# A change to a kernel

A Trainium2 kernel in raw Bass. Each change is traced through the code before it is run; then its result is given, and at the end why.

## The inputs

From the reference program:

~~~python
kernel_name = 'mk_sandwich_d2_jaxref_r4_47f5c3'
~~~

The reference program's inputs, by name, type and shape:

~~~text
L0_attn_x: float32 [8, 1024, 256]
L0_attn_W_qkv: float32 [256, 768]
L0_attn_b_qkv: float32 [768]
L0_attn_W_proj: float32 [256, 256]
L0_attn_b_proj: float32 [256]
L0_ffn_weight: float32 [256, 256]
L0_ffn_disha: float32 [64, 256]
L1_attn_ln1_g: float32 [256]
L1_attn_ln1_b: float32 [256]
L1_attn_Wq: float32 [256, 1024]
L1_attn_Wk: float32 [256, 1024]
L1_attn_Wv: float32 [256, 1024]
L1_attn_Wo: float32 [1024, 256]
L1_attn_ln2_g: float32 [256]
L1_attn_ln2_b: float32 [256]
L1_attn_Wf1: float32 [256, 1024]
L1_attn_Wf2: float32 [1024, 256]
L1_ffn_Wg: float32 [256, 8]
L1_ffn_W1: float32 [8, 256, 1024]
L1_ffn_b1: float32 [8, 1024]
L1_ffn_W2: float32 [8, 1024, 256]
L1_ffn_b2: float32 [8, 256]
~~~

## The kernel

This version passes the check below. Parts that the changes do not touch are left out, as marked.

~~~python
from contextlib import ExitStack
import concourse.bass as bass
from concourse import mybir
F32 = mybir.dt.float32
BF16 = mybir.dt.bfloat16
F32R = mybir.dt.float32r
I32 = mybir.dt.int32
U32 = mybir.dt.uint32
ALU = mybir.AluOpType
ACT = mybir.ActivationFunctionType
AX = mybir.AxisListType
P = 128
B, T, D = 8, 1024, 256
N = B * T
CD = D // P
TT = T // P
SPLIT = 4097.0
HALF = 512
# ... lines 19 to 24 stand in the diff
KTERM = (0, 0, 0, 1, 1, 2)
KS = DH0 * len(QTERM)
KM = KS + 3
H1, DH1 = 16, 64
E1 = H1 * DH1
DF = 1024
MF = DF // P
G4 = 4
SUP = T // (G4 * P)
DV = DH1 + 1
E, HE = 8, 1024
# ... lines 36 to 38 left out
class Ring:
    def __init__(self, sem, name, slots, units):
# ... lines 41 to 44 left out
        self.evacuated = [sem(f"{name}_evacuated{s}") for s in range(slots)]
    def slot(self, u):
        return u % self.slots
    def wait_free(self, eng, b, u):
        eng.wait_ge(self.evacuated[u % self.slots], b * self.per + self.start + u // self.slots)
    def wait_full(self, eng, b, u):
        eng.wait_ge(self.full[u % self.slots], b * self.per + u // self.slots + 1)
    def wait_evacuated(self, eng, b, u):
        eng.wait_ge(self.evacuated[u % self.slots], b * self.per + self.start + u // self.slots + 1)
    def wait_evacuated_before(self, eng, b, u):
        eng.wait_ge(self.evacuated[u % self.slots], b * self.per + u // self.slots + 2)
    def begin(self, eng):
        for s in self.evacuated:
            eng.sem_inc(s, self.start)
class Chain:
    def __init__(self, sem, name, per):
        self.sem, self.per, self.at = sem(name), per, 0
# ... lines 62 to 76 left out
def build(nc, x, W_qkv, b_qkv, W_proj, b_proj, weight, disha, g1, be1, Wq, Wk, Wv, Wo, g2, be2,
          Wf1, Wf2, Wg, W1, b1, W2, b2, out):
    x_rows = x.rearrange("b t d -> (b t) d")
    out_rows = out.rearrange("b t d -> (b t) d")
    x2_dram = nc.dram_tensor("x2_scratch", (N, D), F32).ap()
    x3_dram = nc.dram_tensor("x3_scratch", (N, D), F32).ap()
    xf_dram = nc.dram_tensor("xf_scratch", (N, D), F32).ap()
    rows_dram = nc.dram_tensor("expert_rows_scratch", (SLOTS, D), F32).ap()
    y_dram = nc.dram_tensor("expert_out_scratch", (SLOTS + P, D), F32).ap()
    with ExitStack() as whole:
        def sb(name, shape, dt=F32):
            return whole.enter_context(nc.sbuf_tensor(name, shape, dt))
        ident = sb("ident", [P, P])
        logits = sb("logits", [P, N // P, E])
        minus_half = sb("minus_half", [P, TT])
# ... lines 92 to 98 stand in the diff
        with ExitStack() as ctx:
            w1 = ctx.enter_context(nc.sbuf_tensor("w_first", [P, N // P], F32))
            w2 = ctx.enter_context(nc.sbuf_tensor("w_second", [P, N // P], F32))
            from1 = ctx.enter_context(nc.sbuf_tensor("from_first", [P, N // P], I32))
            from2 = ctx.enter_context(nc.sbuf_tensor("from_second", [P, N // P], I32))
            routing(nc, logits, xf_dram, rows_dram, w1, w2, from1, from2)
            experts(nc, ident, rows_dram, W1, b1, W2, b2, y_dram)
            combine(nc, minus_half, y_dram, x3_dram, w1, w2, from1, from2, out_rows)
def constants(nc, ident, ident_bf, minus_half):
    with ExitStack() as ctx:
        made = ctx.enter_context(nc.semaphore("c_made"))
        with nc.Block() as block:
            @block.gpsimd
            def _(pool):
                nc.gpsimd.memset(ident[:, :], 0.0).then_inc(made, 1)
                nc.gpsimd.memset(ident_bf[:, :], 0.0).then_inc(made, 1)
                nc.gpsimd.memset(minus_half[:, :], -0.5).then_inc(made, 1)
                pool.wait_ge(made, 3)
                for m in (ident, ident_bf):
                    nc.gpsimd.affine_select(out=m[:, :], in_=m[:, :], compare_op=ALU.not_equal,
                                            fill=1.0, base=0, pattern=[[-1, P]],
                                            channel_multiplier=1).then_inc(made, 1)
                pool.wait_ge(made, 5)
class LayerNorm:
    def __init__(self, nc, ctx, sem, name, n, calls, minus_half, on_act=False):
        self.nc, self.n, self.calls, self.minus_half = nc, n, calls, minus_half
# ... lines 125 to 140 left out
    def summed(self, dve, b, call, chain):
        nc = self.nc
        st = [self.stats[:, :, k] for k in range(6)]
        nc.vector.tensor_tensor(st[0], st[1], st[4], ALU.add)
        nc.vector.tensor_tensor(st[3], st[1], st[4], ALU.subtract)
        chain.link(dve, b, nc.vector.tensor_tensor(st[2], st[2], st[5], ALU.add))
# ... lines 147 to 149 left out
        chain.link(dve, b, nc.vector.tensor_scalar(st[4], st[2], 1.0 / D, EPS, ALU.mult, ALU.add))
        nc.vector.tensor_tensor(self.ve[:, :], st[1], st[4], ALU.add).then_inc(self.var_ready, 1)
    def sum_first(self, dve, b, chain):
        nc, st = self.nc, [self.stats[:, :, k] for k in range(6)]
        chain.wait(dve, b)
        nc.vector.tensor_tensor(st[0], st[1], st[4], ALU.add)
        nc.vector.tensor_tensor(st[3], st[1], st[4], ALU.subtract)
        chain.mark(nc.vector.tensor_tensor(st[2], st[2], st[5], ALU.add))
    def sum_second(self, dve, b, chain):
# ... lines 159 to 163 left out
        chain.mark(nc.vector.tensor_scalar(st[4], st[2], 1.0 / D, EPS, ALU.mult, ALU.add))
    def sum_third(self, dve, b, chain):
        st = [self.stats[:, :, k] for k in range(6)]
        chain.wait(dve, b)
        self.nc.vector.tensor_tensor(self.ve[:, :], st[1], st[4], ALU.add).then_inc(self.var_ready, 1)
    def power(self, pool, b, call):
        pool.wait_ge(self.var_ready, b * self.calls + call + 1)
        self.nc.gpsimd.tensor_tensor(self.rstd[:, :], self.ve[:, :], self.minus_half[:, 0:self.n],
                                     ALU.pow).then_inc(self.rstd_ready, 1)
        if self.on_act:
            pool.wait_ge(self.rstd_ready, b * (2 * self.calls) + 2 * call + 1)
            self.nc.gpsimd.tensor_tensor(self.shift[:, :], self.mean[:, :], self.rstd[:, :],
                                         ALU.mult).then_inc(self.rstd_ready, 1)
    def wait_power(self, eng, b, call):
        per = 2 if self.on_act else 1
        eng.wait_ge(self.rstd_ready, b * (per * self.calls) + per * (call + 1))
    def apply(self, j, out, in_):
        if self.on_act:
            return self.nc.scalar.activation(out, in_, ACT.Identity, bias=self.shift[:, j:j + 1],
# ... lines 183 to 189 stand in the diff
    HB = H0 // 8
    DV0 = DH0 + 1
    QPART = (0, 1, 0)
    KPART = (0, 0, 1)
    KQ = DH0 * len(QPART)
    KX = KQ + 2
    SEGS = [(i, 0, i * P) for i in range(4)] + [(i, 1, max(i * P, HALF)) for i in range(TT)]
    NSEG = len(SEGS)
    NK = HG * NSEG
    PIECES = [(3, 0, 512), (2, 0, 384), (1, 0, 256), (0, 0, 128), (4, 0, 512), (6, 512, 896),
              (5, 512, 768), (4, 512, 640), (5, 0, 512), (6, 0, 512), (7, 0, 512), (7, 512, 1024)]
    LM = 16
    STACK = 16 * 2 * 2 * len(QPART)
    with ExitStack() as ctx:
        def sb(name, shape, dt=F32):
            return ctx.enter_context(nc.sbuf_tensor(name, shape, dt))
        def sem(name):
            return ctx.enter_context(nc.semaphore(name))
        psum_r = ctx.enter_context(nc.psum_tensor("a_scores", [P, 3, 2, HALF], F32))
        psum_o = ctx.enter_context(nc.psum_tensor("a_out", [P, HALF], F32))
        psum_g = ctx.enter_context(nc.psum_tensor("a_general", [P, HALF], F32))
        w_qkv = sb("w_qkv", [P, CD, 3 * D])
        w_proj = sb("w_proj", [P, CD, D])
        w_ffn = sb("w_ffn", [P, CD, D])
# ... lines 214 to 222 stand in the diff
        y = sb("y_att", [P, TT, D])
        yT = sb("yT", [P, CD, T])
        xnT = sb("xnT", [P, CD, T])
        qk_f = sb("qk_f", [P, 2, HALF])
        one = sb("one", [P, 1])
        parts = sb("parts", [P, 2, 2, T], F32R)
        q_st = sb("q_st", [P, PAIRS, T], F32R)
        k_st = sb("k_st", [P, PAIRS, T], F32R)
        v_new = sb("v_new", [P, TT, D])
        v_aug = sb("v_aug", [P, TT, H0 * DV0 + 32 - DV0])
        mx = sb("mx", [P, 2, 2, 2, TT])
        mxb = sb("mxb", [P, 2, 2, 2, TT // 2])
        nm_hi = sb("nm_hi", [32, P], F32R)
        nm_lo = sb("nm_lo", [32, P], F32R)
        probs = sb("probs", [P, 3, 4, HALF])
        oT = sb("oT", [P, 2, HALF])
        rden = sb("rden", [P, 4, 4, 1])
# ... lines 240 to 246 stand in the diff
        w_raw = x_res[:, :, :].rearrange("p j d -> p (j d)")[:, 0:CD * 2 * D].rearrange(
            "p (c n) -> p c n", c=CD)
        weight_sb, disha_sb = att[:, 0:CD, :], att[:, CD, :]
        with nc.Block() as block:
            @block.sync
            def _(sp):
                sp.dma_start(x_in[:, :, :], x_rows[0:T, :].rearrange("(j p) d -> p j d", p=P)
                             ).then_inc(x_loaded, 16)
                w_view = W_qkv.rearrange("(c p) n -> p c n", p=P)
                sp.dma_start(w_raw, w_view[:, :, 0:2 * D]).then_inc(load, 16)
                sp.dma_start(w_qkv[:, :, 2 * D:3 * D], w_view[:, :, 2 * D:3 * D]).then_inc(load, 16)
                sp.dma_start(weight_sb, weight.rearrange("(c p) n -> p c n", p=P)).then_inc(load, 16)
                for a in range(2):
                    sp.dma_start(att[64 * a:64 * a + 64, CD, :], disha).then_inc(load, 16)
                sp.dma_start(bias_v[:, :], b_qkv[2 * D:3 * D].partition_broadcast(P)).then_inc(load, 16)
                sp.dma_start(bias_p[:, :], b_proj.partition_broadcast(P)).then_inc(load, 16)
                sp.dma_start(w_proj[:, :, :], W_proj.rearrange("(c p) n -> p c n", p=P)
                             ).then_inc(load, 16)
                for n in range(2 * HB):
                    for g in range(2):
                        for h2 in range(2):
                            at = n * P + g * 64
                            src = b_qkv[at:at + 64].rearrange("(r h d) -> h d r", h=2, d=DH0)[h2]
# ... lines 270 to 282 stand in the diff
                nc.vector.memset(v_aug[:, :, :], 0.0).then_inc(filled, 1)
                nc.vector.memset(zero[:, :], 0.0).then_inc(filled, 1)
                nc.vector.memset(one[:, :], 1.0).then_inc(filled, 1)
                dve.wait_ge(filled, 1)
                heads = v_aug[:, :, 0:H0 * DV0].rearrange("p j (h d) -> p j h d", d=DV0)
                nc.vector.memset(heads[:, :, :, DH0:DV0], 1.0).then_inc(filled, 1)
                dve.wait_ge(load, 16 * (8 + 8 * HB))
                nc.vector.tensor_scalar(bias_qk[:, 0:HB], bias_qk[:, 0:HB], SCALE, None,
                                        ALU.mult).then_inc(filled, 1)
                for c in range(CD):
                    for g in range(2 * 2 * HB):
                        cols = slice(g * 64, (g + 1) * 64)
                        nc.vector.tensor_copy(
                            w_qkv[:, c, cols].rearrange("p (h d r) -> p r h d", h=2, d=DH0),
                            w_raw[:, c, cols].rearrange("p (r h d) -> p r h d", h=2, d=DH0)
                            ).then_inc(filled, 1)
                dve.wait_ge(turned, 1)
                for c in range(CD):
                    nc.vector.tensor_tensor(w_ffn[:, c, :], psum_r[:, 0, c, 0:D], disha_sb,
                                            ALU.add).then_inc(filled, 1)
# ... lines 303 to 312 stand in the diff
                    rows = slice(64 * h2 + 32, 64 * h2 + 64)
                    nc.gpsimd.memset(k_st[rows, :, :].bitcast(F32), 1.0).then_inc(made, 1)
                    pool.wait_ge(made, 3 + h2)
            @block.tensor
            def _(pe):
                pe.wait_ge(load, 16 * (8 + 8 * HB))
                for c in range(CD):
                    for o in range(CD):
                        last = nc.tensor.transpose(psum_r[:, 0, c, o * P:(o + 1) * P],
                                                   weight_sb[:, o, c * P:(c + 1) * P], ident[:, :])
                last.then_inc(turned, 1)
# ... lines 324 to 372 left out
        R = Ring(sem, "a_scores", 3, PER_R)
        pv_done = sem("a_probs_used")
        attended = sem("a_attended_out")
        mx_ready = sem("a_maxima_ready")
        nm_split = sem("a_minus_max_split")
        nm_placed = [sem(f"a_minus_max_placed{i}") for i in range(2)]
        stacked = [sem(f"a_stacked{hg}") for hg in range(HG)]
        split_hi, split_done = sem("a_split_high"), sem("a_split_done")
        head_norm = sem("a_head_norm_applied")
        tail_norm = sem("a_second_norm_applied")
        applied = sem("a_tail_norm_applied")
        x1_ready, x2_ready = sem("a_x1_ready"), sem("a_x2_ready")
# ... lines 385 to 390 stand in the diff
        CUT = [n for n in range(NSEG) if SEGS[n][2] == SEGS[n][0] * P]
        def cuts(k):
            return k // NSEG * len(CUT) + CUT.index(k % NSEG) + 1
        chain_h = Chain(sem, "a_head_chain", 3)
        chain_t = Chain(sem, "a_tail_chain", 3 * 3)
        ln_h = LayerNorm(nc, ctx, sem, "a_ln_head", TT, 1, minus_half, on_act=True)
        ln_t = LayerNorm(nc, ctx, sem, "a_ln_tail", TT, 3, minus_half, on_act=True)
        PV0 = 3
        def turns(eng, turn, before, after):
            before()
            turn(0, GU_FIRST, RU_TURN, True, False)
# ... lines 402 to 405 left out
        with nc.Block() as block:
            @block.sync
            def _(sp):
                G.begin(sp)
                R.begin(sp)
                sp.sem_inc(pv_done, PV0)
                sp.sem_inc(attended, 1)
                sp.sem_inc(split_done, 2)
                sp.sem_inc(x2_ready, 1)
                xv, x2v = batch_view(x_rows), batch_view(x2_dram)
# ... lines 416 to 481 left out
            def _(pe):
                def four_turned(src, of, c):
                    for j in range(4):
                        last = nc.tensor.transpose(psum_g[:, j * P:(j + 1) * P], of(src, j, c),
                                                   ident[:, :])
# ... lines 487 to 497 left out
                def unit(b, r, U, what):
# ... lines 499 to 519 left out
                    elif name == "N":
                        par = i % 2
                        last = nc.tensor.matmul(psum_g[0:32, 0:P],
                                                mx[:, par, :, :, :].rearrange("p h r j -> p (h r j)"),
                                                ident[:, :], start=True, stop=True)
                    elif name == "QK":
                        m, qk, half = i // 4, i // 2 % 2, i % 2
                        for c in range(CD):
                            last = nc.tensor.matmul(psum_g[:, :],
                                                    w_qkv[:, c, qk * D + m * P:qk * D + (m + 1) * P],
                                                    xnT[:, c, half * HALF:(half + 1) * HALF],
                                                    start=(c == 0), stop=(c == CD - 1))
                    elif name == "V":
                        last = two_tiles(i, xnT, w_qkv[:, :, 2 * D:3 * D])
                    elif name == "P":
                        last = two_tiles(i, yT, w_proj)
# ... lines 536 to 548 stand in the diff
                    if mk % NSEG == 0 and pair == 0:
                        pe.wait_ge(stacked[hg], (b + 1) * STACK)
                    R.wait_free(pe, r, u)
                    for h2 in range(2):
                        rows = slice(64 * h2, 64 * h2 + KQ)
# ... lines 554 to 563 stand in the diff
                    u, w = U["S", k, pair], (half + 1) * HALF - q0
                    if k % NSEG == 0 and pair == 0:
                        pe.wait_ge(nm_placed[hg % 2], (b * 2 + hg // 2 + 1) * 64)
                    R.wait_free(pe, b, u)
                    for h2 in range(2):
                        rows = slice(64 * h2, 64 * h2 + KX)
                        last = nc.tensor.matmul(psum_r[:, R.slot(u), h2, 0:w],
                                                k_st[rows, 2 * hg + pair, i * P:(i + 1) * P],
                                                q_st[rows, 2 * hg + pair, q0:q0 + w], start=True,
                                                stop=True)
                    last.then_inc(R.full[R.slot(u)], 1)
                def values(b, U, k):
                    hg, (i, half, q0) = k // NSEG, SEGS[k % NSEG]
                    w = (half + 1) * HALF - q0
# ... lines 578 to 586 left out
                    for h4 in range(4):
                        h = hg * 4 + h4
                        last = nc.tensor.matmul(
                            psum_o[32 * h4:32 * h4 + 32, q0 - half * HALF:HALF],
                            v_aug[:, i, h * DV0:h * DV0 + 32], probs[:, k % 3, h4, 0:w],
                            start=(i == 0), stop=True, skip_group_check=True)
# ... lines 593 to 629 left out
            def _(act):
                def take(b, r, U, what):
# ... lines 632 to 640 left out
                    else:
                        G.wait_full(act, r, U[what])
                        if name == "T1":
                            last = nc.scalar.copy(xnT[:, c, half * HALF:(half + 1) * HALF], psum_g[:, :])
                        elif name in ("YT", "T2"):
                            last = nc.scalar.copy(yT[:, c, half * HALF:(half + 1) * HALF], psum_g[:, :])
# ... lines 647 to 649 left out
                    last.then_inc(G.evacuated[0], 1)
                def exponentials(b, RU, k, pair):
                    i, half, q0 = SEGS[k % NSEG]
                    w, u = (half + 1) * HALF - q0, RU["S", k, pair]
# ... lines 654 to 656 left out
                    nc.scalar.activation(probs[:, k % 3, 2 * pair:2 * pair + 2, 0:w],
                                         psum_r[:, R.slot(u), :, 0:w],
                                         ACT.Exp).then_inc(R.evacuated[R.slot(u)], 1)
# ... lines 660 to 702 left out
            def _(pool):
                ones = one[:, :].broadcast_to([P, HALF])
                heads = v_aug[:, :, 0:H0 * DV0].rearrange("p j (h d) -> p j h d", d=DV0)
                def split(b, r, U, i, first=False):
                    m, qk, half = i // 4, i // 2 % 2, i % 2
                    cols = slice(half * HALF, (half + 1) * HALF)
# ... lines 709 to 713 left out
                    nc.gpsimd.tensor_tensor(parts[:, qk, 0, cols], f, ones, ALU.mult
                                            ).then_inc(split_hi, 1)
                    pool.wait_ge(split_hi, b * 8 + i + 1)
                    nc.gpsimd.tensor_tensor(parts[:, qk, 1, cols], f, parts[:, qk, 0, cols].bitcast(F32),
# ... lines 718 to 725 left out
                def add(b, i, call):
                    pool.wait_ge(applied, b * 8 + 4 * call + i + 1)
                    nc.gpsimd.tensor_tensor(x_res[:, 2 * i:2 * i + 2, :], x_res[:, 2 * i:2 * i + 2, :],
                                            att[:, 2 * i:2 * i + 2, :], ALU.add
                                            ).then_inc(x2_ready if call else x1_ready, 1)
                def cut(b, RU, k):
                    for pair in range(2):
                        R.wait_evacuated(pool, b, RU["S", k, pair])
                    pool.sem_inc(cut_begun, 1)
                    p = probs[:, k % 3, :, 0:P]
                    nc.gpsimd.affine_select(out=p, in_=p, compare_op=ALU.is_ge, fill=0.0, base=0,
                                            pattern=[[0, 4], [1, P]],
# ... lines 738 to 741 left out
                def turn(b, U, RU, with_head, with_tail):
                    for k in range(NK):
# ... lines 744 to 757 left out
                        if with_tail and k in FIRST_ADDS:
                            if k == 16:
                                pool.wait_ge(res_loaded, b * 16)
                            add(b - 1, FIRST_ADDS[k], 0)
                        if with_tail and k in LAST_ADDS:
                            add(b - 1, LAST_ADDS[k], 1)
# ... lines 764 to 774 left out
                def after(b):
                    ln_t.power(pool, b, 0)
                    pool.wait_ge(res_loaded, b * 16 + 16)
                    for i in range(4):
                        add(b, i, 0)
                    ln_t.power(pool, b, 1)
                    ln_t.power(pool, b, 2)
                    for i in range(4):
                        add(b, i, 1)
                turns(pool, turn, before, after)
            @block.vector
            def _(dve):
                def reduce(b, r, U, mk, pair):
                    hg, (j, k0, k1) = mk // NSEG % HG, PIECES[mk % NSEG]
                    u, w, par = U["M", mk, pair], k1 - k0, mk // NSEG % 2
# ... lines 790 to 798 stand in the diff
                    nc.vector.tensor_tensor(out, out, mxb[:, hg % 2, :, :, :].rearrange(
                        "p h r j -> p (h r) j"), ALU.max).then_inc(mx_ready, 1)
                def minus(b, hg, r, u, before=None):
                    G.wait_full(dve, r, u)
                    if before is not None:
                        dve.wait_ge(nm_placed[(hg + 1) % 2], before * 64)
                    nc.vector.tensor_scalar(nm_hi[:, :], psum_g[0:32, 0:P], -1.0, None,
                                            ALU.mult).then_inc(nm_split, 1)
                    dve.wait_ge(nm_split, b * HG + hg + 1)
                    nc.vector.scalar_tensor_tensor(out=nm_lo[:, :], in0=psum_g[0:32, 0:P], scalar=-1.0,
                                                   in1=nm_hi[:, :].bitcast(F32), op0=ALU.mult,
                                                   op1=ALU.subtract).then_inc(G.evacuated[0], 1)
# ... lines 811 to 817 left out
                def divide(b, r, u, v):
# ... lines 819 to 822 left out
                    nc.vector.tensor_tensor(out.rearrange("p j (h d) -> p j h d", h=4), o[:, :, :, 0:DH0],
                                            rden[:, :, :, :].broadcast_to([P, 4, 4, DH0]), ALU.mult
                                            ).then_inc(G.evacuated[0], 1)
                def with_bias(r, u, out, bias):
                    G.wait_full(dve, r, u)
                    nc.vector.tensor_tensor(
                        out, psum_g[:, :].rearrange("p (j n) -> p j n", j=2),
                        bias[:, :].rearrange("p (a n) -> p a n", a=1).broadcast_to([P, 2, D]),
                        ALU.add).then_inc(G.evacuated[0], 1)
# ... lines 832 to 850 left out
                        G.wait_evacuated(dve, r, U["P", tiles[-1] // 2])
# ... lines 852 to 933 left out
def linear_layer(nc, ident, minus_half, x2_dram, g1, be1, Wq, Wk, Wv, Wo, g2, be2, Wf1, Wf2, Wg,
                 x3_dram, xf_dram, logits):
    NP = H1 // 2
# ... lines 937 to 962 left out
    with ExitStack() as ctx:
        def sb(name, shape, dt=F32):
            return ctx.enter_context(nc.sbuf_tensor(name, shape, dt))
        def sem(name):
            return ctx.enter_context(nc.semaphore(name))
        R = 3
        psum_g = ctx.enter_context(nc.psum_tensor("l_general", [P, R, HALF], F32))
        psum_a = ctx.enter_context(nc.psum_tensor("l_scores", [P, 2, HALF], F32))
        psum_n = ctx.enter_context(nc.psum_tensor("l_num", [P, 2, HALF], F32))
        psum_u = ctx.enter_context(nc.psum_tensor("l_update", [P, HALF], F32))
# ... lines 973 to 982 left out
        nT1 = {part: sb(f"l_nT1_{part}", [P, CD, HALF], F32R) for part in ("hi", "lo")}
        nT2 = sb("l_nT2", [P, CD, HALF])
        qT = sb("l_qT", [P, NP, HALF])
        kT = sb("l_kT", [P, NP, HALF])
# ... lines 987 to 992 left out
        oT = sb("l_oT", [P, ME, HALF])
        hT = qT
        ex = o[:, :, :].rearrange("p s (a n) -> p (s a) n", n=HALF)
# ... lines 996 to 999 left out
        made = sem("l_mask_made")
# ... lines 1001 to 1005 left out
        def part_of(part, n):
            return w_qkv[part][:, n, :, :].rearrange("p c (a k) -> p (c a) k", k=HALF)
        with nc.Block() as block:
            @block.gpsimd
            def _(pool):
                nc.gpsimd.memset(keep[:, :], 1.0).then_inc(made, 1)
                pool.wait_ge(made, 1)
                nc.gpsimd.affine_select(out=keep[:, :], in_=keep[:, :], compare_op=ALU.is_ge,
                                        fill=0.0, base=0, pattern=[[1, P]],
                                        channel_multiplier=-1).then_inc(made, 1)
                nc.gpsimd.memset(state[:, :, :], 0.0).then_inc(made, 1)
                pool.wait_ge(made, 3)
# ... lines 1018 to 1044 left out
        ln1 = LayerNorm(nc, ctx, sem, "l_ln1", G4, 2, minus_half, on_act=True)
        ln2 = LayerNorm(nc, ctx, sem, "l_ln2", G4, 1, minus_half)
        ln3 = LayerNorm(nc, ctx, sem, "l_ln3", G4, 2, minus_half)
# ... lines 1048 to 1057 left out
        with nc.Block() as block:
            @block.sync
            def _(sp):
                for ring in (G, A, NUM, UP):
                    ring.begin(sp)
                sp.sem_inc(cleared, 1)
# ... lines 1064 to 1072 left out
                for dst, w in ((wo, Wo), (wf1, Wf1), (wf2, Wf2), (wg, Wg)):
                    sp.dma_start(dst[:, :, :], w.rearrange("(c p) n -> p c n", p=P)).then_inc(load, 16)
# ... lines 1075 to 1092 left out
            def _(pe):
                def turn(g, u0, norm):
                    for c in range(CD):
                        u = u0 + c
                        G.wait_free(pe, g, u)
                        for j in range(G4):
                            last = nc.tensor.transpose(psum_g[:, G.slot(u), j * P:(j + 1) * P],
                                                       norm[:, j, c * P:(c + 1) * P], ident[:, :])
                        last.then_inc(G.full[G.slot(u)], 1)
                def by_feature(g, u, w, cols, nT):
                    G.wait_free(pe, g, u)
                    for c in range(CD):
                        last = nc.tensor.matmul(psum_g[:, G.slot(u), :], w[:, c, cols], nT[:, c, :],
# ... lines 1106 to 1116 left out
                def score(g, d):
                    j = d // 2
                    cols = slice(j * P, (j + 1) * P)
                    for h2 in range(2):
                        A.wait_free(pe, g, 2 * d + h2)
                    for i in range(4):
                        for h2 in range(2):
                            p, rows = d % 2 * 4 + i, slice(64 * h2, 64 * h2 + 64)
                            last = nc.tensor.matmul(psum_a[:, h2, i * P:(i + 1) * P],
                                                    kT[rows, p, cols], qT[rows, p, cols],
# ... lines 1127 to 1129 left out
                def turn_o(g, U, j):
                    NUM.wait_evacuated(pe, g, j * NG + NG - 1)
                    for half in range(2):
                        u = U["O"] + 2 * j + half
                        G.wait_free(pe, g, u)
                        for m in range(4):
                            last = nc.tensor.transpose(psum_g[:, G.slot(u), m * P:(m + 1) * P],
                                                       o[:, j % 2, (4 * half + m) * P:(4 * half + m + 1) * P],
                                                       ident[:, :])
# ... lines 1139 to 1149 left out
                def next_v(r, g, U):
                    pe.wait_ge(lo_ready, CD * g + CD)
                    for j in range(G4):
                        for half in range(2):
                            u = U["V"] + 2 * j + half
                            G.wait_free(pe, r, u)
                            split_product(psum_g[:, G.slot(u), :],
                                          lambda a, c: nT1[a][:, c, j * P:(j + 1) * P],
                                          lambda b, c: w_qkv[b][:, 0, c, half * HALF:(half + 1) * HALF]
# ... lines 1159 to 1173 left out
                def group(g, b, s, U, first, last_group):
                    for i in range(NQK):
                        u, cols = U["QK"] + i, slice(i % NP * P, (i % NP + 1) * P)
                        G.wait_free(pe, g, u)
                        split_product(psum_g[:, G.slot(u), :],
                                      lambda a, c: w_qkv[a][:, 1 + i // NP, c, cols],
# ... lines 1180 to 1185 left out
                    for j in range(G4):
                        for half in range(2):
                            u = U["KT"] + 2 * j + half
                            G.wait_free(pe, g, u)
                            for m in range(4):
                                last = nc.tensor.transpose(psum_g[:, G.slot(u), m * P:(m + 1) * P],
                                                           kT[:, 4 * half + m, j * P:(j + 1) * P],
                                                           ident[:, :])
# ... lines 1194 to 1200 left out
                    for n in range(NCH):
# ... lines 1202 to 1208 left out
                        for p2 in range(2):
                            p = 2 * g4 + p2
                            nc.tensor.matmul(psum_n[:, NUM.slot(n), p2 * 2 * DV:(p2 + 1) * 2 * DV],
                                             qT[:, p, j * P:(j + 1) * P], state[:, p, :],
                                             start=True, stop=False, skip_group_check=True)
                            for h2 in range(2):
                                h4 = 2 * p2 + h2
                                last = nc.tensor.matmul(
                                    psum_n[:, NUM.slot(n), h4 * DV:(h4 + 1) * DV],
                                    scores[:, d % 2, h2, p % 4, :], v_aug[:, j, 4 * g4 + h4, :],
                                    start=False, stop=True, skip_group_check=True)
# ... lines 1220 to 1243 left out
                    for m in range(MF):
                        by_feature(g, U["F1"] + m, wf1, slice(m * P, (m + 1) * P), nT2)
# ... lines 1246 to 1260 left out
            def _(act):
                def turned(r, u0, nT, n):
                    for c in range(CD):
# ... lines 1264 to 1271 left out
                        ins.then_inc(G.evacuated[G.slot(u)], 1)
                def first_norms(g, s, call, stored=None):
                    src, dst, ready = ((x2[:, s, :, :], a3[:, s, :, :], a3_ready),
# ... lines 1275 to 1278 left out
                    for j in range(G4):
                        last = ln1.apply(j, dst[:, j, :], src[:, j, :])
                    last.then_inc(ready, 1)
                def next_v(r, U):
                    for i in range(8):
# ... lines 1284 to 1286 left out
                        nc.scalar.copy(v_aug[:, j, 8 * half:8 * half + 8, 0:DH1],
                                       psum_g[:, G.slot(u), :].rearrange("p (h d) -> p h d", d=DH1)
                                       ).then_inc(G.evacuated[G.slot(u)], 1)
                def group(g, b, s, U, first, last_group):
# ... lines 1291 to 1300 left out
                    for i in range(8):
# ... lines 1302 to 1304 left out
                        nc.scalar.copy(kt[:, j, half * HALF:(half + 1) * HALF],
                                       psum_g[:, G.slot(u), :]).then_inc(G.evacuated[G.slot(u)], 1)
                    for i in range(8):
# ... lines 1308 to 1312 left out
                        nc.scalar.copy(oT[:, 4 * half:4 * half + 4, j * P:(j + 1) * P],
                                       psum_g[:, G.slot(u), :].rearrange("p (m q) -> p m q", m=4)
                                       ).then_inc(G.evacuated[G.slot(u)], 1)
# ... lines 1316 to 1319 left out
                    for m in range(MF):
                        u = U["F1"] + m
                        G.wait_full(act, g, u)
                        nc.scalar.activation(hT[:, m, :], psum_g[:, G.slot(u), :],
                                             ACT.Gelu).then_inc(G.evacuated[G.slot(u)], 1)
# ... lines 1325 to 1332 left out
            def _(pool):
# ... lines 1334 to 1339 left out
                def last_norms(g, s):
                    ln3.power(pool, g, 0)
                    pool.wait_ge(a3_normed, g + 1)
                    nc.gpsimd.tensor_tensor(x2[:, s, :, :], x2[:, s, :, :], a3[:, s, :, :],
                                            ALU.add).then_inc(x3_ready, 1)
# ... lines 1345 to 1368 left out
            def _(dve):
# ... lines 1370 to 1408 left out
                def keep_logits(r, g, U):
                    for i in range(2):
                        u = U["L"] + i
                        G.wait_full(dve, r, u)
                        dst = logits[:, bass.ds(g * G4 + 2 * i, 2), :]
                        nc.vector.tensor_copy(dst, psum_g[:, G.slot(u), 0:2 * E].rearrange(
                            "p (j e) -> p j e", j=2)).then_inc(G.evacuated[G.slot(u)], 1)
                def mask_scores(g, d):
                    for h2 in range(2):
                        A.wait_full(dve, g, 2 * d + h2)
                        nc.vector.tensor_tensor(
# ... lines 1420 to 1422 left out
                            ALU.mult).then_inc(A.evacuated[h2], 1)
                def add_a3(g, s, u0):
                    for i in range(2):
                        G.wait_full(dve, g, u0 + i)
                        nc.vector.tensor_tensor(a3[:, s, 2 * i:2 * i + 2, :],
# ... lines 1428 to 1430 left out
                                                ALU.add).then_inc(G.evacuated[G.slot(u0 + i)], 1)
                    for i in range(2):
                        G.wait_evacuated(dve, g, u0 + i)
                def group(g, b, s, U, first, last_group):
                    for i in range(NQK):
# ... lines 1436 to 1438 left out
                        dst = (qT if i < NP else kT)[:, i % NP, :]
                        dve.wait_ge(ex_ready, g * NQK + i + 1)
                        nc.vector.scalar_tensor_tensor(
                            out=dst, in0=psum_g[:, G.slot(u), :], scalar=0.0,
                            in1=ex[:, i % 4, :], op0=ALU.max, op1=ALU.add
                            ).then_inc(G.evacuated[G.slot(u)], 1)
# ... lines 1445 to 1447 left out
                    for n in range(NCH):
# ... lines 1449 to 1459 left out
                        nc.vector.tensor_tensor(
# ... lines 1461 to 1464 left out
                            ALU.mult).then_inc(NUM.evacuated[NUM.slot(n)], 1)
# ... lines 1466 to 1468 left out
                        for h2 in range(2):
                            rows, cols = slice(64 * h2, 64 * h2 + 64), slice(h2 * DV, h2 * DV + DV)
                            st = state[rows, 2 * g4:2 * g4 + 2, cols]
                            last = nc.vector.tensor_tensor(st, st, up[rows, :, cols], ALU.add)
                        last.then_inc(UP.evacuated[0], 1)
# ... lines 1474 to 1504 left out
def routing(nc, logits, xf_dram, rows_dram, w1, w2, from1, from2):
    NT = N // P
    with ExitStack() as ctx:
        def sb(name, shape, dt=F32):
            return ctx.enter_context(nc.sbuf_tensor(name, shape, dt))
        def sem(name):
            return ctx.enter_context(nc.semaphore(name))
        psum = ctx.enter_context(nc.psum_tensor("r_psum", [P, 2, HALF], F32))
        before = sb("r_before", [P, P])
# ... lines 1514 to 1523 left out
        row = sb("r_row", [P, NT])
# ... lines 1525 to 1529 left out
        made = sem("r_made")
# ... lines 1531 to 1540 left out
        with nc.Block() as block:
            @block.gpsimd
            def _(pool):
                for e in range(E):
                    nc.gpsimd.memset(index[:, e:e + 1], float(e - E)).then_inc(made, 1)
                nc.gpsimd.memset(ones[:, :], 1.0).then_inc(made, 1)
                nc.gpsimd.memset(before[:, :], 1.0).then_inc(made, 1)
                pool.wait_ge(made, E + 2)
                nc.gpsimd.affine_select(out=before[:, :], in_=before[:, :], compare_op=ALU.is_ge,
                                        fill=0.0, base=-1, pattern=[[1, P]],
                                        channel_multiplier=-1).then_inc(made, 1)
                pool.wait_ge(made, E + 3)
# ... lines 1553 to 1574 left out
            def _(pe):
                pe.wait_ge(made, E + 3)
# ... lines 1577 to 1586 left out
            def _(dve):
# ... lines 1588 to 1593 left out
                dve.wait_ge(made, E)
                src = logits
                for k in range(2):
                    link(nc.vector.tensor_reduce(best[k][:, :], src[:, :, :], AX.X, ALU.max))
                    link(nc.vector.tensor_tensor(t0[:, :, :], src[:, :, :], spread(best[k]), ALU.is_equal))
                    link(nc.vector.tensor_tensor(t0[:, :, :], t0[:, :, :], idx, ALU.mult))
                    link(nc.vector.tensor_reduce(place[k][:, :], t0[:, :, :], AX.X, ALU.min))
                    link(nc.vector.tensor_tensor(picked[k][:, :, :], idx, spread(place[k]), ALU.is_equal))
                    if k == 0:
                        link(nc.vector.scalar_tensor_tensor(out=left[:, :, :], in0=picked[0][:, :, :],
                                                            scalar=NEG, in1=logits[:, :, :],
                                                            op0=ALU.mult, op1=ALU.add))
# ... lines 1606 to 1608 left out
                nc.vector.tensor_tensor(both[:, :, :], picked[0][:, :, :], picked[1][:, :, :],
                                        ALU.add).then_inc(picked_ready, 1)
# ... lines 1611 to 1616 left out
                while d < NT:
                    nc.vector.tensor_copy(count[1 - a][:, 0:d, :], count[a][:, 0:d, :])
                    link(nc.vector.tensor_tensor(count[1 - a][:, d:NT, :], count[a][:, d:NT, :],
                                                 count[a][:, 0:NT - d, :], ALU.add))
                    a, d = 1 - a, 2 * d
                link(nc.vector.tensor_tensor(count[a][:, :, :], count[a][:, :, :], within, ALU.add))
                dve.wait_ge(exp_ready, 1)
                link(nc.vector.tensor_scalar(gate[1][:, :], gap[:, :], 1.0, None, ALU.add))
                link(nc.vector.reciprocal(gate[0][:, :], gate[1][:, :]))
                link(nc.vector.tensor_tensor(gate[1][:, :], gate[0][:, :], gap[:, :], ALU.mult))
                for k, (w, source) in enumerate(((w1, from1), (w2, from2))):
                    link(nc.vector.tensor_tensor(t0[:, :, :], picked[k][:, :, :], count[a][:, :, :],
                                                 ALU.mult))
                    link(nc.vector.tensor_reduce(row[:, :], t0[:, :, :], AX.X, ALU.add))
                    link(nc.vector.tensor_scalar(kept[:, :], row[:, :], float(CAP), None, ALU.is_lt))
                    link(nc.vector.scalar_tensor_tensor(out=row[:, :], in0=place[k][:, :],
                                                        scalar=float(CT * P), in1=row[:, :],
                                                        op0=ALU.mult, op1=ALU.add))
                    link(nc.vector.tensor_tensor(row[:, :], row[:, :], kept[:, :], ALU.mult))
                    nc.vector.tensor_scalar(source[:, :], row[:, :], float(SLOTS), None, ALU.add)
                    ins = nc.vector.tensor_scalar(to[k][:, :], row[:, :], float(SLOTS), None, ALU.add)
                    link(ins)
                    link(nc.vector.tensor_tensor(w[:, :], gate[k][:, :], kept[:, :], ALU.mult))
                dve.sem_inc(to_ready, 1)
def experts(nc, ident, rows_dram, W1, b1, W2, b2, y_dram):
# ... lines 1642 to 1647 left out
    NW = 2 * CD * HE // HALF
# ... lines 1649 to 1666 left out
    with ExitStack() as ctx:
        def sb(name, shape, dt=F32):
            return ctx.enter_context(nc.sbuf_tensor(name, shape, dt))
        def sem(name):
            return ctx.enter_context(nc.semaphore(name))
        psum_t = ctx.enter_context(nc.psum_tensor("e_turned", [P, 2, HALF], F32))
        psum_h = ctx.enter_context(nc.psum_tensor("e_hidden", [P, 4, HALF], F32))
        psum_y = ctx.enter_context(nc.psum_tensor("e_out", [P, 2, HALF], F32))
        raw = sb("e_weights", [P, NW, HALF])
        w = {part: sb(f"e_weights_{part}", [P, 2, NW, HALF], F32R) for part in ("hi", "lo")}
        b1_sb = sb("e_b1", [P, 2, MH])
        b2_sb = sb("e_b2", [P, 2, D])
        rows = sb("e_rows", [P, 4, D])
        whole = sb("e_to_split", [P, TMP, HALF])
        rT = {part: sb(f"e_rT_{part}", [P, 2, CD, HALF], F32R) for part in ("hi", "lo")}
        hT = {part: sb(f"e_hT_{part}", [P, 2, MH, HALF], F32R) for part in ("hi", "lo")}
# ... lines 1683 to 1714 left out
        def of_expert(src, e, pattern, **sizes):
            return src[bass.ds(e, 1), :, :].rearrange(pattern, **sizes)
        with nc.Block() as block:
            @block.sync
            def _(sp):
                for ring in (TU, HU, YU):
                    ring.begin(sp)
                for s in y_stored:
                    sp.sem_inc(s, 16)
# ... lines 1724 to 1731 left out
                def turn(i, seq, more):
                    for q in range(NQ):
# ... lines 1734 to 1746 left out
                        sp.dma_start(rows[:, 0:n, :],
# ... lines 1748 to 1756 left out
            def _(pe):
                def turned(i, q):
                    n = GROUPS[q % NGR][1]
                    pe.wait_ge(rows_loaded, i * (16 * NQ) + 16 * q + 16)
                    for c in range(CD):
                        u = q * CD + c
                        TU.wait_free(pe, i, u)
                        for j in range(n):
                            last = nc.tensor.transpose(psum_t[:, c, j * P:(j + 1) * P],
                                                       rows[:, j, c * P:(c + 1) * P], ident[:, :])
# ... lines 1767 to 1809 left out
            def _(act):
# ... lines 1811 to 1820 left out
                def turn(i, seq, more):
                    for at, (kind, q, m, slot) in enumerate(with_slots(seq)):
# ... lines 1823 to 1843 left out
                        nc.scalar.activation(whole[:, slot, 0:n], h, ACT.Gelu_apprx_tanh, bias=bias
                                             ).then_inc(HU.evacuated[HU.slot(u)], 1)
# ... lines 1846 to 1853 left out
            def _(dve):
# ... lines 1855 to 1860 left out
                def low(i, seq, at, what):
# ... lines 1862 to 1869 left out
                    if kind == "T":
                        u = q * CD + m
                        dve.wait_ge(t_hi, i * (NQ * CD) + u + 1)
                        nc.vector.tensor_tensor(rT["lo"][:, q % 2, m, 0:n], psum_t[:, m, 0:n],
                                                rT["hi"][:, q % 2, m, 0:n].bitcast(F32),
                                                ALU.subtract).then_inc(TU.evacuated[m], 1)
# ... lines 1876 to 1880 left out
                def finish(i, q):
# ... lines 1882 to 1885 left out
                    for s in range(2):
                        j0, k = 2 * s, min(2, n - 2 * s)
                        YU.wait_full(dve, i, 2 * q + s)
                        nc.vector.tensor_tensor(
# ... lines 1890 to 1892 left out
                            ALU.add).then_inc(YU.evacuated[s], 1)
# ... lines 1894 to 1917 left out
def combine(nc, minus_half, y_dram, x3_dram, w1, w2, from1, from2, out_rows):
    XG = 4
    NG = N // P // XG
    R = 4
    with ExitStack() as ctx:
        def sb(name, shape, dt=F32):
            return ctx.enter_context(nc.sbuf_tensor(name, shape, dt))
        def sem(name):
            return ctx.enter_context(nc.semaphore(name))
# ... lines 1927 to 1934 left out
        ln = LayerNorm(nc, ctx, sem, "f_ln", XG, NG, minus_half)
        xv = x3_dram.rearrange("(g j p) d -> g p j d", p=P, j=XG)
        ov = out_rows.rearrange("(g j p) d -> g p j d", p=P, j=XG)
        with nc.Block() as block:
            @block.gpsimd
            def _(pool):
                def gather(g):
                    if g >= R:
                        pool.wait_ge(out_ready, g - R + 1)
                    for j in range(XG):
                        t = g * XG + j
                        for dst, idx in ((y1, from1), (y2, from2)):
                            nc.gpsimd.indirect_dma_start(
                                out=dst[:, g % R, j, :], out_offset=None, in_=y_dram,
# ... lines 1949 to 1970 left out
            def _(dve):
                for g in range(NG):
# ... lines 1973 to 1979 left out
                    for j in range(XG):
                        t = g * XG + j
                        last = nc.vector.scalar_tensor_tensor(
                            out=y1[:, r, j, :], in0=y2[:, r, j, :], scalar=w2[:, t:t + 1],
                            in1=y1[:, r, j, :], op0=ALU.mult, op1=ALU.add)
# ... lines 1985 to 1991 left out
                    nc.vector.tensor_tensor(x3[:, r, :, :], x3[:, r, :, :], y1[:, r, :, :],
                                            ALU.add).then_inc(out_ready, 1)
# ... lines 1994 to 2013 left out
~~~

## The check

Each version is built for the chip and then run in the instruction-level simulator with its race detector on. The run must end, and the outputs must be finite and agree with the reference within bounds. A version can fail by a data race, a semaphore race, a deadlock, NaN or inf, wrong values, a read of memory that it has not written, or a refusal by the build. The simulator fills memory that was never written with NaN and refuses most reads of bytes that still belong to an earlier tile.

## Change 1, to the kernel above

~~~diff
--- before.py
+++ after.py
@@ -19,6 +19,7 @@
 EPS = 1e-5
 EPS_DEN = 1e-6
 NEG = -1e30
+LEAST = -3.4e38
 H0, DH0 = 16, 16
 SCALE = DH0 ** -0.5
 QTERM = (0, 1, 2, 0, 1, 0)
@@ -92,7 +93,7 @@
         with ExitStack() as ctx:
             ident_bf = ctx.enter_context(nc.sbuf_tensor("ident_bf", [P, P], BF16))
             constants(nc, ident, ident_bf, minus_half)
-            softmax_layer(nc, ident, ident_bf, minus_half, x_rows, W_qkv, b_qkv, W_proj, b_proj,
+            softmax_layer(nc, ident, minus_half, x_rows, W_qkv, b_qkv, W_proj, b_proj,
                           weight, disha, x2_dram, rows_dram, y_dram)
         linear_layer(nc, ident, minus_half, x2_dram, g1, be1, Wq, Wk, Wv, Wo, g2, be2, Wf1, Wf2, Wg,
                      x3_dram, xf_dram, logits)
@@ -183,7 +184,7 @@
                                              scale=self.rstd[:, j:j + 1])
         return self.nc.vector.tensor_scalar(out, in_, self.mean[:, j:j + 1], self.rstd[:, j:j + 1],
                                             ALU.subtract, ALU.mult)
-def softmax_layer(nc, ident, ident_bf, minus_half, x_rows, W_qkv, b_qkv, W_proj, b_proj, weight,
+def softmax_layer(nc, ident, minus_half, x_rows, W_qkv, b_qkv, W_proj, b_proj, weight,
                   disha, x2_dram, rows_dram, y_dram):
     HG = H0 // 4
     PAIRS = H0 // 2
@@ -214,9 +215,7 @@
         bias_qk = sb("bias_qk", [P, 2 * HB])
         bias_v = sb("bias_v", [P, D])
         bias_p = sb("bias_p", [P, D])
-        mask_qk = sb("mask_qk", [P, P], BF16)
-        idh = sb("ident_halves", [P, 2, P], BF16)
-        mqh = sb("mask_qk_halves", [P, 2, P], BF16)
+        mask = sb("mask", [P, HALF])
         x_in = sb("x_in", [P, TT, D])
         x_res = sb("x_res", [P, TT, D])
         att = sb("att", [P, TT, D])
@@ -240,7 +239,6 @@
         zero = sb("zero", [P, D])
         load = sem("a_weights_loaded")
         made = sem("a_masks_made")
-        halves = sem("a_halves_placed")
         turned = sem("a_weight_turned")
         filled = sem("a_constants_filled")
         x_loaded = sem("a_x_loaded")
@@ -270,13 +268,6 @@
                             lo = 64 * g + 32 * h2
                             sp.dma_start(bias_qk[lo:lo + 32, n:n + 1], src,
                                          allow_slow_non_contiguous=True).then_inc(load, 16)
-                sp.wait_ge(made, 2)
-                for h2 in range(2):
-                    for t in range(2):
-                        rows, dst = slice(64 * t, 64 * t + 64), slice(64 * h2, 64 * h2 + 64)
-                        for out, in_ in ((idh, ident_bf), (mqh, mask_qk)):
-                            sp.dma_start(out[dst, t, :], in_[rows, :]).then_inc(halves, 16)
-                sp.wait_ge(halves, 16 * 8)
                 sp.wait_ge(load, 16 * (8 + 8 * HB))
             @block.vector
             def _(dve):
@@ -303,10 +294,10 @@
                 dve.wait_ge(filled, 5 + 4 * HB * CD + CD)
             @block.gpsimd
             def _(pool):
-                nc.gpsimd.memset(mask_qk[:, :], 0.0).then_inc(made, 1)
+                nc.gpsimd.memset(mask[:, :], 0.0).then_inc(made, 1)
                 pool.wait_ge(made, 1)
-                nc.gpsimd.affine_select(out=mask_qk[:, :], in_=mask_qk[:, :], compare_op=ALU.is_ge,
-                                        fill=NEG, base=0, pattern=[[-1, P]],
+                nc.gpsimd.affine_select(out=mask[:, HALF - P:HALF], in_=mask[:, HALF - P:HALF],
+                                        compare_op=ALU.is_ge, fill=NEG, base=0, pattern=[[-1, P]],
                                         channel_multiplier=1).then_inc(made, 1)
                 pool.wait_ge(made, 2)
                 for h2 in range(2):
@@ -385,6 +376,7 @@
         x2_stored, res_loaded = sem("a_x2_stored"), sem("a_residual_loaded")
         v_copied = sem("a_v_copied")
         rden_ready = sem("a_denominators_ready")
+        masking = sem("a_masking_begun")
         zeroed = sem("a_rows_zeroed")
         probs_cut = sem("a_probs_cut")
         cut_begun = sem("a_cut_begun")
@@ -536,13 +528,6 @@
                     elif name == "F":
                         last = two_tiles(i, yT, w_ffn)
                     last.then_inc(G.full[0], 1)
-                def masked(u, h2, cols, mask):
-                    rows = slice(64 * h2, 64 * h2 + 64)
-                    for t in range(2):
-                        last = nc.tensor.matmul(psum_r[:, R.slot(u), h2, cols], idh[rows, t, :],
-                                                mask[rows, t, :], start=False, stop=(t == 1),
-                                                skip_group_check=True)
-                    return last
                 def maxima(b, r, U, mk, pair):
                     hg, (j, k0, k1) = mk // NSEG % HG, PIECES[mk % NSEG]
                     u, w = U["M", mk, pair], k1 - k0
@@ -554,10 +539,7 @@
                         last = nc.tensor.matmul(psum_r[:, R.slot(u), h2, 0:w],
                                                 q_st[rows, 2 * hg + pair, j * P:(j + 1) * P],
                                                 k_st[rows, 2 * hg + pair, k0:k1], start=True,
-                                                stop=(k1 != (j + 1) * P), skip_group_check=True)
-                    if k1 == (j + 1) * P:
-                        for h2 in range(2):
-                            last = masked(u, h2, slice(w - P, w), mqh)
+                                                stop=True)
                     last.then_inc(R.full[R.slot(u)], 1)
                 def scores(b, U, k, pair):
                     hg, (i, half, q0) = k // NSEG, SEGS[k % NSEG]
@@ -790,9 +772,16 @@
                     R.wait_full(dve, r, u)
                     out = (mx[:, par, :, pair, j:j + 1] if k0 == 0 else
                            mxb[:, par, :, pair, j - 4:j - 3])
-                    nc.vector.tensor_reduce(out.rearrange("p h a -> p (h a)"),
-                                            psum_r[:, R.slot(u), :, 0:w],
-                                            AX.X, ALU.max).then_inc(R.evacuated[R.slot(u)], 1)
+                    if k1 == (j + 1) * P:
+                        dve.sem_inc(masking, 1)
+                        for h2 in range(2):
+                            s = psum_r[:, R.slot(u), h2, 0:w]
+                            last = nc.vector.tensor_tensor_reduce(
+                                s, s, mask[:, HALF - w:HALF], 1.0, LEAST, ALU.add, ALU.max, out[:, h2, :])
+                    else:
+                        last = nc.vector.tensor_reduce(out.rearrange("p h a -> p (h a)"),
+                                                       psum_r[:, R.slot(u), :, 0:w], AX.X, ALU.max)
+                    last.then_inc(R.evacuated[R.slot(u)], 1)
                 def together(hg, r, U, mk):
                     R.wait_evacuated(dve, r, U["M", mk, 1])
                     out = mx[:, hg % 2, :, :, 4:8].rearrange("p h r j -> p (h r) j")
~~~

### Trace

1. The hunks in order.
 - `LEAST = -3.4e38` is added.
 - `ident_bf` leaves the call and the signature of `softmax_layer`.
 - `mask_qk` (256 B a partition), `idh` and `mqh` (512 B each) go, and `mask` [128, 512] F32 (2048 B) comes.
 - Semaphore `halves` goes.
 - The eight placing DMAs go, with `sp.wait_ge(made, 2)` and the wait for `16 * 8`.
 - The memset and `affine_select` on Pool now fill `mask`.
 - Semaphore `masking` comes.
 - PE helper `masked` goes, and so does its use in `maxima`, whose matmul now has `stop=True`.
 - DVE `reduce` takes two `tensor_tensor_reduce` per diagonal piece, reading and writing `psum_r` and reading `mask`.

2. Names. The call passes `nc, ident, minus_half, x_rows, ...` and the def takes the same order, so every positional argument lands on its name. `constants(nc, ident, ident_bf, minus_half)` still has its tensor. The printed uses of `idh`, `mqh`, `mask_qk` and `halves` are all removed. Apart from Pool's in-place `affine_select`, the local `mask` is read only in `reduce`; the parameter of that name belonged to the deleted helper.

3. Space. Growth is 2048 - 1280 = 768 B.
 - Outer: 512 + 2048 + 32 + 256 = 2848.
 - Weights and biases: 6144 + 2048 + 2048 + 16 + 1024 + 1024 = 12304. Mask: 2048.
 - `x_in`, `x_res`, `att`, `y`, `yT`, `xnT`: 49152. `qk_f` and `one`: 4100. `parts`: 16384. `q_st` and `k_st`: 65536.
 - `v_new`: 8192. `v_aug`: 8 * 287 * 4 = 9184. `mx`, `mxb`, `nm_hi`, `nm_lo`: 1408.
 - `probs`: 24576. `oT` and `rden`: 4160. `zero`: 1024.
 - Total: 200916 B, plus several hundred bytes for two LayerNorms whose allocations are partly left out.
 The Trainium skill's SBUF page gives about 208 KiB usable, 212992 B. About 11 KiB remains on the printed lines. The semaphore count is unchanged, one out and one in.

4. Who writes `mask` before it is read? Pool does `memset(mask[:, :], 0.0)` over all 512 columns, waits `made` 1, then selects on columns 384 to 511 and waits `made` 2. The later memsets of `k_st` wait for 3 and 4. The increments run 1, 2, 3, 4, as before. The DVE readers are in a later `nc.Block()`, after Pool has waited for the completed writes. No column is left unwritten, and the tensor lives in the same `ctx`.

5. The removed waits. `sp.wait_ge(made, 2)` and the `halves` wait guarded only the DMAs that went. The `load` count `8 + 8 * HB` never included them: x uses its own semaphore, and the deleted DMAs incremented `halves`. It stays exact.

6. Is the mask turned the right way? The select keeps where `p - k >= 0` and puts -1e30 elsewhere. In `maxima` the stationary operand is `q_st[..., j*P:(j+1)*P]`, so the partition is the query and the column is the key. Keys after the query are masked. The old product, identity halves times mask halves, added the same matrix. The direction is kept.

7. Widths, by piece.
 - (3,0,512): 512 = 4*128, w = 512, slice 0:512, triangle on the last 128 columns, keys 384 to 511, the diagonal of j = 3.
 - (0,0,128): w = 128, slice 384:512, only the triangle.
 - (6,512,896): 896 = 7*128, w = 384, slice 128:512, 256 zeros then the triangle on keys 768 to 895.
 - (4,0,512): 640 is not 512, so the plain reduce runs; all its keys precede the query.
 - (7,512,1024): w = 512, diagonal at 896.
 Eight of the twelve pieces take the new branch, the same set that took `masked`.

8. The output. `mx[:, par, :, pair, j:j + 1]` is [128, 2, 1], so `out[:, h2, :]` is [128, 1], one value per partition, as an accumulator output needs. For j = 4, k0 = 512 it is `mxb[..., 0:1]`. h2 = 0 and 1 fill the two entries that one `tensor_reduce` filled. `together` later joins j = 4 to 7 with `mxb`. No entry is lost.

9. The arithmetic. Each element is s + mask, with a scale of 1.0, then the maximum starting from -3.4e38. That start is finite in fp32, whose limit is about 3.4028e38, and below -1e30. The diagonal element is always unmasked, so the maximum is a real score. Adding 0 in fp32 leaves the rest alone. The masked values written back to PSUM are finite and are overwritten by the slot's next unit.

10. Operands. The instruction takes one tensor from PSUM (`s`) and one from SBUF (`mask`); the Trainium skill's PSUM page allows at most one PSUM tensor input on VectorE, and asks 4-byte dtypes for writes, which F32 meets. Both start at partition 0. h2 = 0 is one 2 KiB bank and h2 = 1 the next, and w * 4 is at most 2048 B. Output equals input element by element, so no shifted overlap arises. The argument order fits scale, scalar, op0, op1, accumulator; the Trainium skill does not describe the call itself.

11. Can PE touch the slot while DVE now writes it? PE does `R.wait_free(pe, r, u)` before the first matmul and increments `R.full` on the last one, h2 = 1. DVE does `R.wait_full(dve, r, u)`, then `dve.sem_inc(masking, 1)`, then the two instructions, both behind that wait on one queue. `last.then_inc(R.evacuated[...], 1)` hangs on h2 = 1 only. Is h2 = 0 done by then? The PSUM page states that the VectorE queue is strict FIFO, and the DRAIN text of the Vector page has the next op start only once the pipe is empty, unless it is not held. The increment is on the completion of the later one, after h2 = 0's stream in that queue. The accumulator output of h2 = 0 is followed by a full further instruction. This closes, with slightly less certainty than a separate increment would give.

12. Ring counts. Each (mk, pair) still gives exactly one `full` and one `evacuated` increment, in either branch. `together` waits for the evacuation of pair 1 of the last piece before it reads `mx`, which covers the accumulator writes.

13. `masking`: nobody waits on it, so no wait can be met by a wrong increment, and it blocks nothing. It only sits on the DVE sequencer between the wait and the instruction. Per batch it gains 4 * 2 * 8 = 64. `cut_begun` on Pool has the same form.

14. Accumulation state. `start=True` now stands on every maxima matmul, and no matmul without it follows in that slot. A DVE write neither sets nor clears the bits, but the next unit starts afresh, so stale or masked data is never added. `stop=True` closes the group before DVE reads.

15. Weighing. No printed line shows a fault. The riskiest new access is the in-place DVE write of `psum_r` by h2 = 0 without its own increment. It is closed by `R.wait_full` before it and by `last.then_inc(R.evacuated...)` after the following instruction on the same in-order queue. The remaining doubt is how the builder takes `tensor_tensor_reduce` with a maximum and a PSUM output. The forecast is a pass.

Verdict before the run: it passes the check (chance of passing: 80 in 100).

### Result

The version passed the check. It also gave the right result on a Trainium2 chip.

## Why change 1 passed

A near version failed with a data race:

~~~text
RaceCondition: Single-core race (core 0)
WRITE(masked_scores) without proper synchronization with prior op WRITE(masked_scores) which is DVE instruction #43, but this WRITE is only synchronized with DVE instructions through #41.
[cut]
~~~

From that version to this one:

~~~diff
--- before.py
+++ after.py
@@ -217,5 +217,4 @@
         bias_p = sb("bias_p", [P, D])
         mask = sb("mask", [P, HALF])
-        masked = sb("masked_scores", [P, HALF])
         x_in = sb("x_in", [P, TT, D])
         x_res = sb("x_res", [P, TT, D])
@@ -378,4 +377,5 @@
         v_copied = sem("a_v_copied")
         rden_ready = sem("a_denominators_ready")
+        masking = sem("a_masking_begun")
         zeroed = sem("a_rows_zeroed")
         probs_cut = sem("a_probs_cut")
@@ -774,8 +774,9 @@
                            mxb[:, par, :, pair, j - 4:j - 3])
                     if k1 == (j + 1) * P:
+                        dve.sem_inc(masking, 1)
                         for h2 in range(2):
+                            s = psum_r[:, R.slot(u), h2, 0:w]
                             last = nc.vector.tensor_tensor_reduce(
-                                masked[:, 0:w], psum_r[:, R.slot(u), h2, 0:w], mask[:, HALF - w:HALF],
-                                1.0, LEAST, ALU.add, ALU.max, out[:, h2, :])
+                                s, s, mask[:, HALF - w:HALF], 1.0, LEAST, ALU.add, ALU.max, out[:, h2, :])
                     else:
                         last = nc.vector.tensor_reduce(out.rearrange("p h a -> p (h a)"),
~~~

The easiest place to break was the full-size output that `tensor_tensor_reduce` must write besides its maximum. Here it goes back onto its input: `s = psum_r[:, R.slot(u), h2, 0:w]`. The two instructions of one piece therefore write different banks. A slot comes back to DVE only through `R.evacuated`, PE's `R.wait_free(pe, r, u)`, new matmuls, and `R.wait_full(dve, r, u)`. That chain orders each write against the earlier one on the same bytes. The first instruction has no increment of its own; the increment on `last`, the second one on the in-order DVE queue, stands for both.

The near version sent every output to `masked[:, 0:w]`, one scratch tensor outside the ring. Both `h2` writes and every later diagonal piece hit the same bytes, with no DVE wait between the two of one piece. The message reports a write of `masked_scores` against a prior write by DVE instruction #43, with synchronization only through #41. The pair is likely `h2 = 0` followed by `h2 = 1` of one piece. The rule that overwrites by two DVE instructions need a synchronization comes from the message. The diff also adds `dve.sem_inc(masking, 1)`, which has no wait; its separate effect was not run. The near version on the chip was not run.

The trace in hindsight. Step 11 decided it: the slot's full and evacuated handshake covers the in-place writes, with the increment of `h2 = 1` standing for `h2 = 0`. Steps 6 to 9 close the mask's width, direction and start value, and step 14 the accumulation bits. The recount gives 200916 B, eight diagonal pieces of twelve and 64 increments of `masking` per batch, as written. No step that decides the result is false. Step 9 overstates one point: the slot's next unit can be narrower, so some masked values may stay in PSUM; that is harmless, because `reduce` and `exponentials` read only the columns `0:w` that their own unit's matmuls wrote. Step 3 left out LayerNorm allocations that are not printed. Step 11 leaned on queue order for completion, and step 10 left the call's form open; the pass in the simulator and the right result on the chip settle both for this kernel.

To carry over. When a fused reduce gains a full-size output, check which bytes that output hits on consecutive instructions: a lone scratch tensor needs a wait between same-engine writes, while writing back onto a ring slot inherits that slot's full and evacuated waits.
